# Layer-norm normalisation moved from the Activation engine to the Pool engine, and the Vector engine's row-pick sequence split into separate steps

A Trainium2 kernel in raw Bass, reviewed for correctness before it was run.

## The reference

~~~python
import numpy as np
import jax
import jax.numpy as jnp
def _softmax(x, axis=-1):
    return jax.nn.softmax(x, axis=axis)
def _gelu(x):
    return jax.nn.gelu(x, approximate=True)
def _silu(x):
    return jax.nn.silu(x)
def _sigmoid(x):
    return jax.nn.sigmoid(x)
def _layernorm(x, axis=-1, eps=1e-05):
    m = jnp.mean(x, axis=axis, keepdims=True)
    v = jnp.var(x, axis=axis, keepdims=True)
    return (x - m) / jnp.sqrt(v + eps)
def _scatter_add(tgt, idx, src, axis=0):
    return tgt.at[idx].add(src)
def _segment_sum(src, seg, n):
    return jax.ops.segment_sum(src, seg, n)
kernel_name = 'mk_flamingo_gated_d2_seqx_r4_698d0b'
def setup_inputs(seed: int=0):
    np.random.seed(seed)
    _w = jnp.asarray
    def _rec_inputs():
        import jax
        import jax.numpy as jnp
        _rk = jax.random.key(seed)
        x = 7.22e-05 + 1 * jax.random.normal(jax.random.fold_in(_rk, 1), (32, 112, 256), jnp.float32)
        _lenS = 112 - jax.random.randint(jax.random.fold_in(_rk, 7), (32,), 0, max(1, 112 // 4) + 1, jnp.int32)
        _lenS2 = 375 - jax.random.randint(jax.random.fold_in(_rk, 8), (32,), 0, max(1, 375 // 4) + 1, jnp.int32)
        _ctx_768P = jax.random.normal(jax.random.fold_in(_rk, 11), (32, 16, 192), jnp.float32)
        _ctx_768c = jax.random.dirichlet(jax.random.fold_in(_rk, 511), 0.3 * jnp.ones((16,), jnp.float32), (32, 375))
        _ctx_768t = jnp.einsum('bsk,bkd->bsd', _ctx_768c, _ctx_768P)
        _ctx_768t = _ctx_768t * jax.lax.rsqrt(jnp.mean(jnp.square(_ctx_768t)) + 1e-12) * 0.953939
        ctx_768 = -0.000191848 + 0.999787 * (_ctx_768t + 0.3 * jax.random.normal(jax.random.fold_in(_rk, 611), (32, 375, 192), jnp.float32))
        _g = jax.random.normal(jax.random.fold_in(_rk, 9001), (2, 2), jnp.float32)
        _g = jnp.sign(_g) * jnp.maximum(jnp.abs(_g), 1.0) + (_g == 0) * 1.0
        g_xattn = _g[0]
        g_ffn = _g[1]
        return (x, ctx_768, g_xattn, g_ffn)
    x, ctx_768, g_xattn, g_ffn = _rec_inputs()
    def _L0_xattn_setup():
        import jax, jax.numpy as jnp
        import numpy as np
        DIM_Q = 256
        DIM_KV = 192
        N_HEADS = 4
        def _split_heads(x):
            b, l, d = x.shape
            return x.reshape(b, l, N_HEADS, d // N_HEADS).transpose(0, 2, 1, 3)
        key = jax.random.key(seed)
        ks = jax.random.split(key, 7)
        b, lq, lkv = (4, 512, 512)
        q = jax.random.normal(ks[0], (b, lq, DIM_Q), dtype=jnp.float32)
        kv = jax.random.normal(ks[1], (b, lkv, DIM_KV), dtype=jnp.float32)
        s_q = 1.0 / np.sqrt(DIM_Q)
        s_kv = 1.0 / np.sqrt(DIM_KV)
        Wq = jax.random.normal(ks[2], (DIM_Q, DIM_Q), dtype=jnp.float32) * s_q
        Wk = jax.random.normal(ks[3], (DIM_Q, DIM_KV), dtype=jnp.float32) * s_kv
        Wv = jax.random.normal(ks[4], (DIM_Q, DIM_KV), dtype=jnp.float32) * s_kv
        Wo = jax.random.normal(ks[5], (DIM_Q, DIM_Q), dtype=jnp.float32) * s_q
        bo = jax.random.normal(ks[6], (DIM_Q,), dtype=jnp.float32) * 0.01
        return {'q': q, 'kv': kv, 'Wq': Wq, 'Wk': Wk, 'Wv': Wv, 'Wo': Wo, 'bo': bo}
    _L0_xattn_all = _L0_xattn_setup()
    _L0_xattn_in = {k: v for k, v in _L0_xattn_all.items() if k in ('Wq', 'Wk', 'Wv', 'Wo', 'bo')}
    del _L0_xattn_all
    def _L0_ffn_setup():
        import jax, jax.numpy as jnp
        import numpy as np
        ALPHA = 1.0
        key = jax.random.key(seed)
        ks = jax.random.split(key, 7)
        B, S, IN, OUT = (8, 2048, 256, 256)
        RANK, DDIM, UDIM = (4, 100, 50)
        return {'hidden_states': jax.random.normal(ks[0], (B, S, IN), dtype=jnp.float32), 'W': jax.random.normal(ks[1], (OUT, IN), dtype=jnp.float32) * 0.02, 'b': jax.random.normal(ks[2], (OUT,), dtype=jnp.float32) * 0.02, 'lora_down': jax.random.normal(ks[3], (RANK, DDIM), dtype=jnp.float32) * 0.1, 'lora_up': jax.random.normal(ks[4], (UDIM, RANK), dtype=jnp.float32) * 0.1, 'down_aux': jax.random.normal(ks[5], (DDIM, IN), dtype=jnp.float32) * 0.03, 'up_aux': jax.random.normal(ks[6], (OUT, UDIM), dtype=jnp.float32) * 0.03}
    _L0_ffn_all = _L0_ffn_setup()
    _L0_ffn_in = {k: v for k, v in _L0_ffn_all.items() if k in ('W', 'b', 'lora_down', 'lora_up', 'down_aux', 'up_aux')}
    del _L0_ffn_all
    def _L1_xattn_setup():
        import jax, jax.numpy as jnp
        import numpy as np
        B, LQ, LK = (4, 512, 512)
        D1, D2, H = (256, 192, 256)
        key = jax.random.key(seed)
        ks = jax.random.split(key, 9)
        s1, s2, sh = (1.0 / np.sqrt(D1), 1.0 / np.sqrt(D2), 1.0 / np.sqrt(H))
        return {'query': jax.random.normal(ks[0], (B, LQ, D1), jnp.float32), 'key': jax.random.normal(ks[1], (B, LK, D2), jnp.float32), 'value': jax.random.normal(ks[2], (B, LK, D2), jnp.float32), 'Wq': jax.random.normal(ks[3], (D1, H), jnp.float32) * s1, 'bq': jax.random.normal(ks[4], (H,), jnp.float32) * s1, 'Wk': jax.random.normal(ks[5], (D2, H), jnp.float32) * s2, 'bk': jax.random.normal(ks[6], (H,), jnp.float32) * s2, 'Wv': jax.random.normal(ks[7], (D2, H), jnp.float32) * s2, 'bv': jax.random.normal(ks[8], (H,), jnp.float32) * s2}
    _L1_xattn_all = _L1_xattn_setup()
    _L1_xattn_in = {k: v for k, v in _L1_xattn_all.items() if k in ('Wq', 'bq', 'Wk', 'bk', 'Wv', 'bv')}
    del _L1_xattn_all
    def _L1_ffn_setup():
        import jax, jax.numpy as jnp
        import numpy as np
        NUM_HEADS = 16
        TOP_K = 2
        key = jax.random.key(seed)
        ks = jax.random.split(key, 5)
        B, S, D, E = (4, 512, 256, 8)
        scale = 0.02
        return {'x': jax.random.normal(ks[0], (B, S, D), dtype=jnp.float32), 'W_qkv': jax.random.normal(ks[1], (D, 3 * D), dtype=jnp.float32) * scale, 'b_qkv': jnp.zeros((3 * D,), dtype=jnp.float32), 'W_gate': jax.random.normal(ks[2], (D, E), dtype=jnp.float32) * scale, 'b_gate': jnp.zeros((E,), dtype=jnp.float32), 'W_experts': jax.random.normal(ks[3], (E, D, D), dtype=jnp.float32) * scale, 'b_experts': jnp.zeros((E, D), dtype=jnp.float32)}
    _L1_ffn_all = _L1_ffn_setup()
    _L1_ffn_in = {k: v for k, v in _L1_ffn_all.items() if k in ('W_qkv', 'b_qkv', 'W_gate', 'b_gate', 'W_experts', 'b_experts')}
    del _L1_ffn_all
    return {'x': x, 'ctx_768': ctx_768, 'g_xattn': g_xattn, 'g_ffn': g_ffn, 'L0_xattn_Wq': _L0_xattn_in['Wq'], 'L0_xattn_Wk': _L0_xattn_in['Wk'], 'L0_xattn_Wv': _L0_xattn_in['Wv'], 'L0_xattn_Wo': _L0_xattn_in['Wo'], 'L0_xattn_bo': _L0_xattn_in['bo'], 'L0_ffn_W': _L0_ffn_in['W'], 'L0_ffn_b': _L0_ffn_in['b'], 'L0_ffn_lora_down': _L0_ffn_in['lora_down'], 'L0_ffn_lora_up': _L0_ffn_in['lora_up'], 'L0_ffn_down_aux': _L0_ffn_in['down_aux'], 'L0_ffn_up_aux': _L0_ffn_in['up_aux'], 'L1_xattn_Wq': _L1_xattn_in['Wq'], 'L1_xattn_bq': _L1_xattn_in['bq'], 'L1_xattn_Wk': _L1_xattn_in['Wk'], 'L1_xattn_bk': _L1_xattn_in['bk'], 'L1_xattn_Wv': _L1_xattn_in['Wv'], 'L1_xattn_bv': _L1_xattn_in['bv'], 'L1_ffn_W_qkv': _L1_ffn_in['W_qkv'], 'L1_ffn_b_qkv': _L1_ffn_in['b_qkv'], 'L1_ffn_W_gate': _L1_ffn_in['W_gate'], 'L1_ffn_b_gate': _L1_ffn_in['b_gate'], 'L1_ffn_W_experts': _L1_ffn_in['W_experts'], 'L1_ffn_b_experts': _L1_ffn_in['b_experts']}
def reference(x, ctx_768, g_xattn, g_ffn, L0_xattn_Wq, L0_xattn_Wk, L0_xattn_Wv, L0_xattn_Wo, L0_xattn_bo, L0_ffn_W, L0_ffn_b, L0_ffn_lora_down, L0_ffn_lora_up, L0_ffn_down_aux, L0_ffn_up_aux, L1_xattn_Wq, L1_xattn_bq, L1_xattn_Wk, L1_xattn_bk, L1_xattn_Wv, L1_xattn_bv, L1_ffn_W_qkv, L1_ffn_b_qkv, L1_ffn_W_gate, L1_ffn_b_gate, L1_ffn_W_experts, L1_ffn_b_experts):
    import jax
    import jax.numpy as jnp
    def _L0_xattn_ref(q, kv, Wq, Wk, Wv, Wo, bo):
        import jax, jax.numpy as jnp
        import numpy as np
        DIM_Q = 256
        DIM_KV = 192
        N_HEADS = 4
        def _split_heads(x):
            b, l, d = x.shape
            return x.reshape(b, l, N_HEADS, d // N_HEADS).transpose(0, 2, 1, 3)
        qp = q @ Wq.T
        kp = kv @ Wk.T
        vp = kv @ Wv.T
        qh, kh, vh = (_split_heads(qp), _split_heads(kp), _split_heads(vp))
        scale = (DIM_Q // N_HEADS) ** (-0.5)
        scores = jnp.einsum('bhqd,bhkd->bhqk', qh, kh) * scale
        attn = jax.nn.softmax(scores, axis=-1)
        ctx = jnp.einsum('bhqk,bhkd->bhqd', attn, vh)
        b, h, lq, hd = ctx.shape
        ctx = ctx.transpose(0, 2, 1, 3).reshape(b, lq, h * hd)
        return ctx @ Wo.T + bo
    def _L0_ffn_ref(hidden_states, W, b, lora_down, lora_up, down_aux, up_aux):
        import jax, jax.numpy as jnp
        import numpy as np
        ALPHA = 1.0
        lilora_weight = up_aux @ (lora_up @ (lora_down @ down_aux))
        base = jnp.einsum('bsi,oi->bso', hidden_states, W) + b
        delta = jnp.einsum('bsi,oi->bso', hidden_states, lilora_weight)
        return base + ALPHA * delta
    def _L1_xattn_ref(query, key, value, Wq, bq, Wk, bk, Wv, bv):
        import jax, jax.numpy as jnp
        import numpy as np
        B, LQ, LK = (4, 512, 512)
        D1, D2, H = (256, 192, 256)
        q = jnp.einsum('bqd,dh->bqh', query, Wq) + bq
        k = jnp.einsum('bkd,dh->bkh', key, Wk) + bk
        v = jnp.einsum('bkd,dh->bkh', value, Wv) + bv
        scores = jnp.einsum('bqh,bkh->bqk', q, k)
        weights = jax.nn.softmax(scores, axis=-1)
        return jnp.einsum('bqk,bkh->bqh', weights, v)
    def _L1_ffn_ref(x, W_qkv, b_qkv, W_gate, b_gate, W_experts, b_experts):
        import jax, jax.numpy as jnp
        import numpy as np
        NUM_HEADS = 16
        TOP_K = 2
        B, S, D = x.shape
        H = NUM_HEADS
        hd = D // H
        E = W_gate.shape[-1]
        qkv = (x @ W_qkv + b_qkv).reshape(B, S, 3, H, hd)
        q, k, v = (qkv[:, :, 0], qkv[:, :, 1], qkv[:, :, 2])
        attn = jnp.einsum('bqhd,bkhd->bhqk', q, k) / jnp.sqrt(jnp.asarray(hd, x.dtype))
        attn = jax.nn.softmax(attn, axis=-1)
        attn_out = jnp.einsum('bhqk,bkhd->bqhd', attn, v).reshape(B, S, D)
        gate = jax.nn.softmax(x @ W_gate + b_gate, axis=-1)
        top_g, top_i = jax.lax.top_k(gate, TOP_K)
        combine = jnp.sum(jax.nn.one_hot(top_i, E, dtype=x.dtype) * top_g[..., None], axis=2)
        expert_out = jnp.einsum('bsd,edf->bsef', x, W_experts) + b_experts
        moe_out = jnp.einsum('bsef,bse->bsf', expert_out, combine)
        return attn_out + moe_out
    x = x + jnp.tanh(g_xattn[0]) * _L0_xattn_ref(_layernorm(x, axis=-1), ctx_768, L0_xattn_Wq, L0_xattn_Wk, L0_xattn_Wv, L0_xattn_Wo, L0_xattn_bo)
    x = x + jnp.tanh(g_ffn[0]) * _L0_ffn_ref(_layernorm(x, axis=-1), L0_ffn_W, L0_ffn_b, L0_ffn_lora_down, L0_ffn_lora_up, L0_ffn_down_aux, L0_ffn_up_aux)
    x = x + jnp.tanh(g_xattn[1]) * _L1_xattn_ref(_layernorm(x, axis=-1), ctx_768, ctx_768, L1_xattn_Wq, L1_xattn_bq, L1_xattn_Wk, L1_xattn_bk, L1_xattn_Wv, L1_xattn_bv)
    x = x + jnp.tanh(g_ffn[1]) * _L1_ffn_ref(_layernorm(x, axis=-1), L1_ffn_W_qkv, L1_ffn_b_qkv, L1_ffn_W_gate, L1_ffn_b_gate, L1_ffn_W_experts, L1_ffn_b_experts)
    return x
_drawn_inputs = setup_inputs
def setup_inputs(seed=0):
    import zlib
    import numpy as np
    out = dict(_drawn_inputs(seed))
    spreads = {'g_ffn': (-1.0, 0.6),
     'L1_ffn_b_qkv': (0.0, 0.1),
     'L1_ffn_b_gate': (0.0, 0.357),
     'L1_ffn_b_experts': (0.0, 0.621)}
    factors = {'L0_xattn_bo': 3.708, 'L1_xattn_bk': 8.0}
    for name, (base, spread) in spreads.items():
        noise = np.random.default_rng([zlib.crc32(name.encode()), seed]).standard_normal(out[name].shape)
        drawn = base * np.exp(spread * noise) if base else spread * noise
        out[name] = jnp.asarray(drawn.astype(out[name].dtype))
    for name, factor in factors.items():
        out[name] = (out[name] * factor).astype(out[name].dtype)
    return out
~~~

## The kernel before

This version passed the check below.

Parts that the change does not touch are left out, as marked.

~~~python
import math
from contextlib import ExitStack
import concourse.bass as bass
from concourse import mybir
F32 = mybir.dt.float32
F16 = mybir.dt.float16
U32 = mybir.dt.uint32
ALU = mybir.AluOpType
ACT = mybir.ActivationFunctionType
AX = mybir.AxisListType
P = 128
SX = 16.0
SW = 256.0
SM = 1024.0
STAGES = 6
LAG = 9
DENSE = 4
ROOM = 34
RING = 4
SHIFT0 = math.log(16) * 8 * SX ** 2
SHIFT2 = math.log(16) * 4 * SX ** 2
EPS = 1e-5
DMA = 16
PEEL = 10
# ... lines 25 to 33 left out
def flamingo_kernel(nc, x, ctx_T, ctx_n, consts, consts16, k_init, gates, b_lin, w_lin, lora_downT, down_aux, lora_upT, up_auxT,
                    w_l1v, w_l1qT, w_l1kT, last_l1q, w_qk, w_vg, w_exp, last_rows, rows_init, sums_init, tab_init, pads, out):
    NB, LQ, D = x.shape
    _, LKP, NKC, DN = ctx_n.shape
    LK = LKP * NKC
    KD = D // P
    H0, HD0 = 4, D // 4
    H1, HD1 = 16, D // 16
    E = w_exp.shape[2]
    NG = 4
    NS = NB - DENSE
    REGION = ROOM * LQ
    LOOPED = NB + 1 - LAG
    FLUSHED = ((NS - LOOPED) * 2 * LQ + E * (LQ - 1)) // LQ
    FLUSHED = (FLUSHED + 1) // 2
    PICKS = LOOPED + FLUSHED
    NW = D + 2
    with ExitStack() as ctx:
        def sb(name, shape, dt=F32):
            return ctx.enter_context(nc.sbuf_tensor(name, shape, dt))
        def pair(name, shape):
            return sb(name + "_hi", shape, F16), sb(name + "_lo", shape, F16)
        def chain(name, steps, by=1):
            return Chain(ctx.enter_context(nc.semaphore(name)), steps, by)
        def sem(name):
            return ctx.enter_context(nc.semaphore(name))
        quad = ctx.enter_context(nc.psum_tensor("quad", [P, 4, 512], F32))
        bankD, bankC, bankB, bankE = (ctx.enter_context(nc.psum_tensor(f"bank{n}", [P, 512], F32)) for n in "DCBE")
# ... lines 62 to 76 left out
        WK, WV, WQ, WO, WF = range(5)
# ... lines 78 to 82 left out
        RANK, UDIM = lora_upT.shape[0], up_auxT.shape[0]
# ... lines 84 to 88 left out
        NQK, NVG = 2 * D, D + E
# ... lines 90 to 92 left out
        NR = D + NQK + NVG + E * D
# ... lines 94 to 103 left out
        sorted_rows = nc.dram_tensor("sorted_rows", [E * REGION + 1, NW], F32, kind="Internal").ap()
        hold = nc.dram_tensor("hold", [NB, P, 3, LK], F16, kind="Internal").ap()
        kvs = sb("kvs", [P, LK], F16)
        kc0 = sb("kc0", [P, 2, LK], F16)
        kcA, kcB, kcm = (sb(n, [P, LK], F16) for n in ("kcA", "kcB", "kcm"))
        ctn = sb("ctn", [LKP, NKC, DN])
        k_hi, k_lo = pair("k", [P, KD, LK])
        v0_hi, v0_lo = pair("v0", [LKP, NKC, H0, HD0 + 1])
        xin, x0, x1, x2 = (sb(n, [LQ, D]) for n in ("xin", "x0", "x1", "x2"))
        x3, xout = sb("x3", [LQ, D]), sb("xout", [LQ, D])
        ln_st = [sb(f"ln{n}_st", [LQ, 6]) for n in range(4)]
        ln_mv = [sb(f"ln{n}_mv", [LQ, 2]) for n in range(4)]
        ln_ve = [sb(f"ln{n}_ve", [LQ, 1]) for n in range(4)]
        ln_rs = [sb(f"ln{n}_rs", [LQ, 1]) for n in range(4)]
        ln_sh = [sb(f"ln{n}_sh", [LQ, 1]) for n in range(4)]
        xn = [sb(f"xn{n}", [LQ, D]) for n in range(4)]
        xT = [pair(f"xT{n}", [P, KD, LQ]) for n in range(4)]
        q_hi, q_lo = pair("q", [P, KD, LQ])
        mx0, m0h = sb("mx0", [LQ, P]), sb("m0h", [P, LQ], F16)
        p0T = sb("p0T", [LKP, 2, NKC, 2, LQ])
        p0_hi, p0_lo = pair("p0", [LKP, 2, NKC, 2, P])
        rec0, o0 = sb("rec0", [LQ, H0]), sb("o0", [LQ, D])
        oT_hi, oT_lo = pair("oT", [P, KD, LQ])
        qp_hi, qp_lo = pair("qp", [P, KD, LQ])
        mx1, m1h = sb("mx1", [LQ, 1]), sb("m1h", [P, LQ], F16)
        p1T = sb("p1T", [LKP, NKC, LQ])
        z = sb("z", [P, KD, LQ])
# ... lines 131 to 155 left out
        SETS = 1 + RING
# ... lines 157 to 168 left out
        A_s = chain("A_s", "ps hi lo")
        wk_s, wv_s, wqo_s = (chain(n + "_s", "hi lo") for n in ("wk", "wv0", "wqo"))
        wf_s, wqk_s, wvg_s = (chain(n + "_s", "less_last hi lo") for n in ("wf", "wqk", "wvg"))
        wex_s = [chain(f"wex{j}_s", "less_last hi lo") for j in range(NG)]
        ct_in, cn_in, x_in = chain("ct_in", "c", DMA), chain("cn_in", "c", DMA), chain("x_in", "x", DMA)
        x0_in = chain("x0_in", "x", DMA)
        held = chain("held", "c", DMA)
        fetched = chain("fetched", "c0 a_hi a_lo b m", DMA)
        stored = chain("stored", "c", DMA)
        ctT = [chain(f"ctT{n}", "hi lo") for n in range(2)]
        kps = chain("kps", "ps hi lo")
        vps = chain("vps", "ps hi lo")
        ln = [chain(f"ln{n}", "stats mean_var var_eps rstd shift xn") for n in range(4)]
        xTs = [chain(f"xT{n}s", "ps hi lo") for n in range(4)]
        qs = chain("qs", "ps hi lo")
        sh0 = [chain(f"sh0_{g}", "ps max") for g in range(2)]
        mt0 = chain("mt0", "ps copy")
        st0 = [chain(f"st0_{g}", "ps exp hi lo") for g in range(2)]
        pv0 = chain("pv0", "ps recip norm")
        ot_s = chain("ot_s", "ps hi lo")
        wo_s = chain("wo_s", "ps x1")
        f0_s = chain("f0_s", "ps x2")
        qps = chain("qps", "ps first hi lo")
        sh1 = chain("sh1", "ps max")
        mt1 = chain("mt1", "ps copy")
# ... lines 194 to 223 left out
        def at(i):
            return [i - s if 0 <= i - s < NB else None for s in range(STAGES)]
        def dense(b):
            return isinstance(b, int) and b >= NS
        def read_xT3(b):
# ... lines 229 to 253 left out
        def _(sp):
# ... lines 255 to 346 left out
            def body(a, b, c, d, e, f, t, more):
                A, B, C, DD, EE, FF = (v is not None for v in (a, b, c, d, e, f))
# ... lines 349 to 371 left out
        def _(pe):
# ... lines 373 to 666 left out
            def body(a, b, c, d, e, f, t):
                A, B, C, DD, EE, FF = (v is not None for v in (a, b, c, d, e, f))
# ... lines 669 to 715 left out
        def _(act):
# ... lines 717 to 791 left out
            def qp_first(c):
                act.wait_ge(qps.sem, qps.after("ps", c))
                if past(c - 1):
                    act.wait_ge(st1.sem, st1.after("ps", c - 1))
                act.activation(m1h[32:33, :], bankC[0:1, LQ:2 * LQ], ACT.Copy, scale=1 / SW).then_inc(qps.sem, 1)
            def max1_copy(c):
                hi(mt1, "ps", c, m1h[0:1, :], bankC[0:1, 0:LQ], 1 / SM, st1, "ps", c - 1)
            def exp1(c):
                act.wait_ge(st1.sem, st1.after("ps", c))
                if past(c - 1):
                    act.wait_ge(zs.sem, zs.after("ps", c - 1))
                act.activation(p1T[:], cols(bankC, NKC, LQ, LKP), ACT.Exp, scale=SX ** -2).then_inc(st1.sem, 1)
            def sums1_copy(c):
                hi(zs, "ps", c, z[:], cols(bankC, KD, LQ), 1.0, o1_s, "ps", c - 1)
            def qk_hi(d):
# ... lines 807 to 812 left out
                act.activation(k2_hi[:], bankD[:, 2 * LQ:4 * LQ].rearrange("p (k w) -> p k w", k=KD), ACT.Copy,
                               scale=1 / SW).then_inc(qk_s.sem, 1)
            def v2_copy(d):
                act.wait_ge(vg_s.sem, vg_s.after("ps", d))
                if past(d - 1):
                    act.wait_ge(pv2.sem, pv2.after("ps", d - 1))
                act.activation(v2_hi[:, :, 0:HD1], bankE[0:LQ, 0:D].rearrange("p (h e) -> p h e", h=H1), ACT.Copy,
                               scale=1 / SW).then_inc(vg_s.sem, 1)
            def gate_exp(d):
                act.wait_ge(vg_s.sem, vg_s.after("negmax", d))
# ... lines 823 to 859 left out
                act.wait_ge(dense_s.sem, dense_s.after("scaled", d))
                for n in range(2):
                    e = 2 * j + n
                    if past(d - 1):
                        if n == 0:
                            act.wait_ge(moe_sum[j].sem, moe_sum[j].after("odd", d - 1))
                        elif j + 1 < NG:
                            act.wait_ge(moe_sum[j + 1].sem, moe_sum[j + 1].after("even", d - 1))
                        else:
                            act.wait_ge(fin.sem, fin.after("sum", b - 1))
                    act.activation(part[:, e, :], bankE[0:LQ, n * D:(n + 1) * D], ACT.Identity, scale=cgS[:, e:e + 1])\
                        .then_inc(moe[j].sem, 1)
            def normalise(n, src, b):
                act.wait_ge(ln[n].sem, ln[n].after("shift", b))
                if past(b - 1):
                    act.wait_ge(xTs[n].sem, xTs[n].after("ps", b - 1))
                    if n == 3 and not dense(b - 1):
                        act.wait_ge(row_s.sem, row_s.after("lo", b - 1))
                w = D if n == 0 else D - 1
                act.activation(xn[n][:, 0:w], src[:, 0:w], ACT.Identity, bias=ln_sh[n][:], scale=ln_rs[n][:]).then_inc(ln[n].sem, 1)
            def xT_hi(n, b, bank, free, fstep, fb=None):
                hi(xTs[n], "ps", b, xT[n][0][:], cols(bank, KD, LQ), 1.0 if n == 3 else SX, free, fstep, b - 1 if fb is None else fb)
            def body(a, b, c, d, e, f, t):
                A, B, C, DD, EE, FF = (v is not None for v in (a, b, c, d, e, f))
                if EE: weigh_experts(0, e)
                if DD: sums1_copy(d)
                if B: xT_hi(0, b, bankB, qs, "ps")
                if EE: wex_hi_copy(2, e)
                if EE: weigh_experts(1, e)
                if EE: max2_copy(e)
                if A: wk_hi(a)
                if B: lora_t1(b)
                if EE: weigh_experts(2, e)
                if C: normalise(1, x1, c)
                if EE: exp2(0, e)
                if A: wv_hi(a)
                if EE: weigh_experts(3, e)
                if B: hi(qs, "ps", b, q_hi[:], cols(bankB, KD, LQ), 1 / SW, st0[1], "ps", b - 1)
                if EE: exp2(1, e)
                if C: xT_hi(1, c, bankC, f0_s, "ps")
                if B: lora_t2(b)
                for tile in t[0:1]: tile_copy(*tile)
                if EE: probs2_hi(1, e)
                if DD: wqk_hi_copy(d)
                if EE: probs2_hi(0, e)
                if B: max0_copy(b)
                for tile in t[0:1]: tile_out(*tile)
                if A: ctxT_hi(a)
                if DD: normalise(3, x3, d)
                if B: exp0(0, b)
                for tile in t[1:2]: tile_copy(*tile)
                if A: wqo_hi(a)
                if B: exp0(1, b)
                if B: probs0_hi(0, b)
                if C: normalise(2, x2, c)
                if B: probs0_hi(1, b)
                if C: xT_hi(2, c, bankC, qps, "ps")
                if DD: xT_hi(3, d, bankD, *read_xT3(d - 1))
                if B: wf_hi(b)
                for tile in t[1:2]: tile_out(*tile)
                if A: keys_hi(a)
                if DD: wex_hi_copy(0, d)
                if C: wex_hi_copy(3, c)
                if C: qp_first(c)
                if C: hi(qps, "first", c, qp_hi[:], cols(bankC, KD, LQ), 1 / SW, st1, "ps", c - 1)
                if DD: v2_copy(d)
                if A: normalise(0, xin, a)
                for tile in t[2:3]: tile_copy(*tile)
                if DD: gate_exp(d)
                if A: values_copy(a)
                if C: max1_copy(c)
                for tile in t[2:3]: tile_out(*tile)
                if B: out0_hi(b)
                if B: A_hi_copy(b)
                if DD: qk_hi(d)
                if C: exp1(c)
                if C: wex_hi_copy(1, c)
            iterations(act, body)
        @block.vector
        def _(dve):
            ts, stt, tt = dve.tensor_scalar, dve.scalar_tensor_tensor, dve.tensor_tensor
            def weights_lo(ch, dst, src, dst_hi):
                dve.wait_ge(ch.sem, ch.after("hi", 0))
                stt(dst, src, SW, dst_hi, ALU.mult, ALU.subtract).then_inc(ch.sem, 1)
            def wk_lo(a):
                if first(a):
# ... lines 946 to 952 left out
            def lora_add(b):
                if first(b):
                    dve.wait_ge(lora_s.sem, lora_s.after("ps", 0))
                    dve.wait_ge(wf_s.sem, wf_s.after("less_last", 0))
                    tt(lin[:, WF], lin[:, WF], bankD[:].rearrange("p (k n) -> p k n", k=KD), ALU.add).then_inc(lora_s.sem, 1)
            def wf_lo(a):
                if first(a):
# ... lines 960 to 963 left out
            def bias_o(a):
                if first(a):
                    dve.wait_ge(gated_s.sem, gated_s.after("b_o", 0))
                    dve.wait_ge(consts_in, 2 * DMA)
                    ts(stack_f[:], stack_f[:], SW, None, ALU.mult).then_inc(blin_s.sem, 1)
                    dve.wait_ge(blin_s.sem, blin_s.after("scaled", 0))
                    dve.tensor_copy(stack_h[:], stack_f[:]).then_inc(blin_s.sem, 1)
                    dve.wait_ge(blin_s.sem, blin_s.after("half", 0))
                    stt(b_o[0:2, :], stack_h[:], keep_hi_row, stack_f[:], ALU.mult, ALU.add).then_inc(blin_s.sem, 1)
            def wqk_lo_half(a):
                if first(a):
# ... lines 975 to 980 left out
            def cols(bank, k, w, rows=P):
                return bank[0:rows, 0:k * w].rearrange("p (k w) -> p k w", k=k)
            def lo(ch, b, dst, src, scale, dst_hi, free, fstep, fb):
                dve.wait_ge(ch.sem, ch.after("hi", b))
                if past(fb):
                    dve.wait_ge(free.sem, free.after(fstep, fb))
                stt(dst, src, scale, dst_hi, ALU.mult, ALU.subtract).then_inc(ch.sem, 1)
            def stats(n, src, ready, step, b):
                dve.wait_ge(ready.sem, ready.after(step, b))
                if past(b - 1):
                    dve.wait_ge(ln[n].sem, ln[n].after("mean_var", b - 1))
                dve.bn_stats(ln_st[n][:], src[:]).then_inc(ln[n].sem, 1)
            def mean_var(n, b):
                dve.wait_ge(ln[n].sem, ln[n].after("stats", b))
                dve.nop(nofuse=True)
                dve.bn_aggr(ln_mv[n][:], ln_st[n][:]).then_inc(ln[n].sem, 1)
            def ctxT_lo(n, a):
                dve.wait_ge(ct_in.sem, ct_in.after("c", a))
# ... lines 999 to 1047 left out
            def max1(c):
                dve.wait_ge(sh1.sem, sh1.after("ps", c))
                if past(c - 1):
                    dve.wait_ge(mt1.sem, mt1.after("ps", c - 1))
                dve.tensor_reduce(mx1[:], bankC[0:LQ, 0:LK], AX.X, ALU.max).then_inc(sh1.sem, 1)
            def recip1(c):
                dve.wait_ge(o1_s.sem, o1_s.after("ps", c))
# ... lines 1055 to 1063 left out
            def k2_lower(d):
# ... lines 1065 to 1067 left out
                stt(k2_lo[:], bankD[:, 2 * LQ:4 * LQ].rearrange("p (k w) -> p k w", k=KD), 1 / SW, k2_hi[:], ALU.mult,
                    ALU.subtract).then_inc(qk_s.sem, 1)
            def v2_lower(d):
                dve.wait_ge(vg_s.sem, vg_s.after("v", d))
                if past(d - 1):
                    dve.wait_ge(pv2.sem, pv2.after("ps", d - 1))
                stt(v2_lo[:, :, 0:HD1], bankE[0:LQ, 0:D].rearrange("p (h e) -> p h e", h=H1), 1 / SW, v2_hi[:, :, 0:HD1],
                    ALU.mult, ALU.subtract).then_inc(vg_s.sem, 1)
            def probs2_lo(g, d):
                dve.wait_ge(st2[g].sem, st2[g].after("hi", d))
                if past(d - 1):
                    dve.wait_ge(pv2.sem, pv2.after("ps", d - 1))
                tt(p2_lo[:, 2 * g:2 * g + 2, :, 0:LQ].rearrange("p n i q -> p (n i) q"),
                   p2T[:, 2 * g:2 * g + 2].rearrange("p n i q -> p (n i) q"),
                   p2_hi[:, 2 * g:2 * g + 2, :, 0:LQ].rearrange("p n i q -> p (n i) q"), ALU.subtract).then_inc(st2[g].sem, 1)
            def gate_logit_max(d):
                dve.wait_ge(vg_s.sem, vg_s.after("lo", d))
                if past(d - 1):
                    dve.wait_ge(vg_s.sem, vg_s.after("negmax", d - 1))
                dve.tensor_reduce(mg[:], bankE[0:LQ, D:D + E], AX.X, ALU.max).then_inc(vg_s.sem, 1)
            def gate_neg(d):
                dve.wait_ge(vg_s.sem, vg_s.after("max", d))
                if past(d - 1):
                    dve.wait_ge(vg_s.sem, vg_s.after("exp", d - 1))
                ts(ng[:], mg[:], -1 / (SX * SW), None, ALU.mult).then_inc(vg_s.sem, 1)
            def gate_max(d):
                dve.wait_ge(vg_s.sem, vg_s.after("exp", d))
                if past(d - 1):
                    dve.wait_ge(gate_s.sem, gate_s.after("weights", d - 1))
                dve.nop(nofuse=True)
                dve.max(top[:], eg[:]).then_inc(gate_s.sem, 1)
            def gate_index(d):
                dve.wait_ge(gate_s.sem, gate_s.after("top", d))
# ... lines 1101 to 1111 left out
            def gate_recip(d):
                dve.wait_ge(vg_s.sem, vg_s.after("exp", d))
                if past(d - 1):
                    dve.wait_ge(gate_s.sem, gate_s.after("weights", d - 1))
                    if dense(d - 1):
                        dve.wait_ge(dense_s.sem, dense_s.after("scaled", d - 1 - NS))
                dve.reciprocal(rsg[:], sg[:]).then_inc(rs_s.sem, 1)
            def positions(d):
                if dense(d):
                    return
                dve.wait_ge(rank_s.sem, rank_s.after("ps", d))
                if past(d - 1):
                    dve.wait_ge(spread.sem, spread.after("r1", d - 1))
                tt(ppos[:], eq[:], ranks.rearrange("p (o e) -> p o e", o=1).broadcast_to([LQ, 2, E]), ALU.mult).then_inc(rank_s.sem, 1)
                dve.wait_ge(rank_s.sem, rank_s.after("prod", d))
                with nc.allow_low_precision(reason="whole numbers below 2 ** 24"):
                    dve.tensor_reduce(pos[:], ppos[:], AX.X, ALU.add).then_inc(rank_s.sem, 1)
            def pick_two(s, counted):
                def step(name, done):
                    done.then_inc(pick_s.sem, 1)
                    dve.wait_ge(pick_s.sem, pick_s.after(name, s))
                if not past(s - 1):
                    dve.wait_ge(tables_in, 4 * DMA)
                step("key", tt(key[:, 0], counted, tab[:, 0, 0], ALU.subtract))
                step("best0", dve.tensor_reduce(best[:, 0:1], key[:, 0], AX.X, ALU.max))
                dve.nop(nofuse=True)
                step("hot0", ts(hot[:, 0], key[:, 0], best[:, 0:1], None, ALU.is_equal))
                step("tab1", stt(tab[:, 1, 0], hot[:, 0], float(LQ), tab[:, 0, 0], ALU.mult, ALU.add))
                step("key1", stt(key[:, 1], hot[:, 0], float(-LQ), key[:, 0], ALU.mult, ALU.add))
                step("best1", dve.tensor_reduce(best[:, 1:2], key[:, 1], AX.X, ALU.max))
                dve.nop(nofuse=True)
                step("hot1", ts(hot[:, 1], key[:, 1], best[:, 1:2], None, ALU.is_equal))
                last = tt(prod[:], hot[:].rearrange("p k (o e) -> p k o e", o=1).broadcast_to([1, 2, 2, E]), tab[:], ALU.mult)
                step("prod", last)
                step("tab0", stt(tab[:, 0, 0], hot[:, 1], float(LQ), tab[:, 1, 0], ALU.mult, ALU.add))
                with nc.allow_low_precision(reason="whole numbers below 2 ** 24"):
                    dve.tensor_reduce(picked[:, bass.ds(s * 4, 4)].rearrange("p (k j) -> p k j", k=2), prod[:], AX.X, ALU.add)                        .then_inc(pick_s.sem, 1)
            def pick(d):
                if not isinstance(d, int) or 4 <= d < LOOPED + 4:
                    pick_two(d - 4, ranks[0:1])
                if isinstance(d, int) and d == NS - 1:
                    dve.tensor_copy(total[:], ranks[0:1]).then_inc(total_s.sem, 1)
                    dve.tensor_copy(totf[:], ranks[0:1]).then_inc(total_s.sem, 1)
                    dve.wait_ge(total_s.sem, total_s.after("whole", 0))
                for m in {NS - 1: range(0, 2), NS: range(2, 4), NS + 1: range(4, 6), NS + 2: range(6, FLUSHED)}.get(d, ()) if isinstance(d, int) else ():
                    pick_two(LOOPED + m, totf[:])
            def max2(g, d):
                dve.wait_ge(sh2.sem, sh2.after("ps", d))
                if past(d - 1):
                    dve.wait_ge(mt2.sem, mt2.after("ps", d - 1))
                dve.tensor_reduce(mx2[:].rearrange("p (n w) -> p n w", n=4)[:, 2 * g:2 * g + 2, 0:4],
                                  quad[0:LQ, 2 * g:2 * g + 2, 0:4 * LQ].rearrange("p n (i k) -> p n i k", i=4),
                                  AX.X, ALU.max).then_inc(sh2.sem, 1)
            def norm2_sums(d):
                pv = bankD[0:LQ, 0:H1 * (HD1 + 1)].rearrange("p (h e) -> p h e", h=H1)
                dve.wait_ge(pv2.sem, pv2.after("ps", d))
                dve.reciprocal(rec2[:].rearrange("p (h o) -> p h o", o=1), pv[:, :, HD1:HD1 + 1]).then_inc(pv2.sem, 1)
            def norm2(d):
# ... lines 1170 to 1173 left out
                tt(o2[:].rearrange("p (h e) -> p h e", h=H1), pv[:, :, 0:HD1],
                   rec2[:].rearrange("p (h o) -> p h o", o=1).broadcast_to([LQ, H1, HD1]), ALU.mult)\
                    .then_inc(pv2.sem, 1)
            def xT_lo(n, b, bank, free, fstep, fb=None):
                lo(xTs[n], b, xT[n][1][:], cols(bank, KD, LQ), 1.0 if n == 3 else SX, xT[n][0][:], free, fstep, b - 1 if fb is None else fb)
            def body(a, b, c, d, e, f, t):
                A, B, C, DD, EE, FF = (v is not None for v in (a, b, c, d, e, f))
# ... lines 1181 to 1199 left out
                if DD: residual(wo_s, "x1", d, x1, bankB, x0, f0_s, "x2", 1)
                if DD: stats(1, x1, wo_s, "x1", d)
                if FF: k2_lower(f)
                if DD: mean_var(1, d)
                if FF: max2(1, f)
                if C: xT_lo(0, c, bankB, qs, "ps")
                if FF: wex_lo_half(0, f)
                if DD: A_lower(d)
                if EE: recip1(e)
                if FF: positions(f)
                if DD: wf_lo(d)
                if EE: residual(o1_s, "x3", e, x3, bankC, x2, None, None, 3)
                if FF: pick(f)
                if A: wk_lo(a)
                if FF: wex_lo_half(2, f)
                if EE: stats(3, x3, o1_s, "x3", e)
                if C: lo(qs, c, q_lo[:], cols(bankB, KD, LQ), 1 / SW, q_hi[:], st0[1], "ps", c - 1)
                if EE: mean_var(3, e)
                if DD: xT_lo(1, d, bankC, f0_s, "ps")
                if C: max0(0, c)
                if C: max0(1, c)
                if DD: residual(f0_s, "x2", d, x2, bankC, x1, o1_s, "x3", 2)
                if FF: probs2_lo(1, f)
                if FF: probs2_lo(0, f)
                if DD: stats(2, x2, f0_s, "x2", d)
# ... lines 1225 to 1241 left out
        def _(pool):
# ... lines 1243 to 1246 left out
            for n in range(1, 4):
                pool.memset(xn[n][:, D - 1:D], SX if n == 3 else 1.0).then_inc(filled, 1)
            pool.memset(m1h[:], 0.0).then_inc(filled, 1)
            pool.memset(v0_hi[:, :, :, HD0:HD0 + 1], SX).then_inc(filled, 1)
# ... lines 1251 to 1257 left out
            pool.memset(p2_hi[:].rearrange("p n i q -> p (n i) q")[:, :, LQ:P], 0.0).then_inc(filled, 1)
            pool.memset(p2_lo[:].rearrange("p n i q -> p (n i) q")[:, :, LQ:P], 0.0).then_inc(filled, 1)
            pool.wait_ge(filled, 3)
            pool.memset(mx2[:].rearrange("p (n w) -> p n w", n=4)[:, :, 4:5], -SHIFT2).then_inc(filled, 1)
            def rstd(n, b):
                pool.wait_ge(ln[n].sem, ln[n].after("mean_var", b))
                pool.nop(nofuse=True)
                pool.tensor_scalar(ln_ve[n][:], ln_mv[n][:, 1:2], EPS, SX ** -2 if n == 3 else 1.0, ALU.add, ALU.mult).then_inc(ln[n].sem, 1)
                pool.wait_ge(ln[n].sem, ln[n].after("var_eps", b))
                if first(b):
                    pool.wait_ge(consts_in, 2 * DMA)
                pool.tensor_tensor(ln_rs[n][:], ln_ve[n][:], minus_half, ALU.pow).then_inc(ln[n].sem, 1)
                pool.wait_ge(ln[n].sem, ln[n].after("rstd", b))
                pool.nop(nofuse=True)
                pool.tensor_scalar(ln_sh[n][:], ln_mv[n][:, 0:1], ln_rs[n][:], -1.0, ALU.mult, ALU.mult).then_inc(ln[n].sem, 1)
            def gate_wo(a):
                if first(a):
                    pool.wait_ge(linear_in, 2 * DMA)
                    pool.wait_ge(gates_s.sem, gates_s.after("tanh", 0))
                    pool.tensor_scalar(lin[:, WO], lin[:, WO], th[:, 0:1], None, ALU.mult).then_inc(gated_s.sem, 1)
            def gate_b_o(a):
                if first(a):
                    pool.tensor_scalar(stack_f[:], stack_f[:], th[0:2, 0:1], None, ALU.mult).then_inc(gated_s.sem, 1)
            def less(ch, w0, w1, row):
                pool.tensor_tensor(w0, w0, row, ALU.subtract)
                pool.tensor_tensor(w1, w1, row[0:P - 1], ALU.subtract).then_inc(ch.sem, 1)
            def less_wf(b):
                if first(b):
                    pool.wait_ge(wf_in, 2 * DMA)
                    less(wf_s, lin[:, WF, 0], lin[0:P - 1, WF, 1], last_f)
            def less_t2(b):
                if first(b):
                    pool.wait_ge(lora_s.sem, lora_s.after("t2", 0))
                    pool.tensor_scalar(t2d[:], t2[:], t2[:, D - 1:D], None, ALU.subtract).then_inc(lora_s.sem, 1)
            def less_l1q(b):
                if first(b):
# ... lines 1294 to 1310 left out
            def gate_wf(b):
                if first(b):
                    pool.wait_ge(lora_s.sem, lora_s.after("added", 0))
                    pool.tensor_scalar(lin[:, WF], lin[:, WF], th[:, 1:2], None, ALU.mult).then_inc(gated_s.sem, 1)
            def gate_wv(b):
                if first(b):
                    pool.wait_ge(layer1_in, 4 * DMA)
                    pool.tensor_scalar(wv1[:, :, 0:D], wv1[:, :, 0:D], th[:, 2:3], None, ALU.mult).then_inc(gated_s.sem, 1)
            def gate_wvg(b):
                if first(b):
                    pool.wait_ge(wvg_s.sem, wvg_s.after("less_last", 0))
                    pool.tensor_scalar(wvg[:, :, 0:D], wvg[:, :, 0:D], th[:, 3:4], None, ALU.mult).then_inc(gated_s.sem, 1)
            def count_rows(d):
                if dense(d):
                    return
                pool.wait_ge(rank_s.sem, rank_s.after("ps", d))
                pool.tensor_tensor(sums[:], sums[:], eq[:, 0, :], ALU.add).then_inc(sums_s.sem, 1)
                pool.wait_ge(sums_s.sem, sums_s.after("first", d))
                pool.tensor_tensor(sums[:], sums[:], eq[:, 1, :], ALU.add).then_inc(sums_s.sem, 1)
            def gate_weights(d):
                pool.wait_ge(gate_s.sem, gate_s.after("eq", d))
# ... lines 1332 to 1337 left out
                pool.nop(nofuse=True)
                pool.tensor_scalar(row_c, top[:, 0:2], rsg[:], ths[0:LQ, 0:1], ALU.mult, ALU.mult).then_inc(gate_s.sem, 1)
            def next_ids(d):
                if dense(d) or first(d):
                    return
                pool.wait_ge(spread.sem, spread.after("r1", d - 1))
                pool.nop(nofuse=True)
                pool.tensor_scalar(row_id, row_id, float(LQ), None, ALU.add).then_inc(id_s.sem, 1)
            def split_rows(d):
                if dense(d):
                    return
                pool.wait_ge(ln[3].sem, ln[3].after("xn", d))
                if past(d - 1):
                    pool.wait_ge(spread.sem, spread.after("r1", d - 1))
                pool.nop(nofuse=True)
                pool.tensor_copy(row_hi, xn[3][:]).then_inc(row_s.sem, 1)
                pool.wait_ge(row_s.sem, row_s.after("hi", d))
                pool.tensor_tensor(row_lo, xn[3][:], row_hi, ALU.subtract).then_inc(row_s.sem, 1)
# ... lines 1356 to 1367 left out
            def add_tile(k, n, u, s):
# ... lines 1369 to 1371 left out
                else:
                    pool.wait_ge(stored.sem, stored.after("c", NS - 1 if n else s + 4))
                    if past(s - 1):
                        q, v = set_of(s - 1)
# ... lines 1376 to 1379 left out
                pool.indirect_dma_start(out.rearrange("b q n -> (b q) n"),
                                        bass.IndirectOffsetOnAxis(tin[n][:, k, D + 1:D + 2].bitcast(U32), 0),
                                        ty[n][:, k, :], None, compute_op=ALU.add).then_inc(added[n].sem, DMA)
            def gate_pick(b):
                if not dense(b):
# ... lines 1385 to 1389 left out
                pool.nop(nofuse=True)
                pool.tensor_scalar(pick0[:], iota, topf[:, 0:1], top[:, 0:1], ALU.is_equal, ALU.mult).then_inc(dense_s.sem, 1)
                pool.tensor_scalar(pick1[:], iota, topf[:, 1:2], top[:, 1:2], ALU.is_equal, ALU.mult).then_inc(dense_s.sem, 1)
            def gate_combine(b):
                if not dense(b):
# ... lines 1395 to 1397 left out
                if past(d - 1):
                    pool.wait_ge(dense_s.sem, dense_s.after("scaled", d - 1))
                pool.tensor_tensor(comb[:], pick0[:], pick1[:], ALU.add).then_inc(dense_s.sem, 1)
            def gate_dense(b):
                if not dense(b):
# ... lines 1403 to 1408 left out
                pool.nop(nofuse=True)
                pool.tensor_scalar(cgS[:], comb[:], rsg[:], ths[0:LQ, 0:1], ALU.mult, ALU.mult).then_inc(dense_s.sem, 1)
            def ctxT_hi(a):
                pool.wait_ge(ct_in.sem, ct_in.after("c", a))
# ... lines 1413 to 1415 left out
                pool.nop(nofuse=True)
                pool.tensor_scalar(kvA[:, 0, :], ctf[:, 0, :], SX, 0.0, ALU.mult, ALU.add).then_inc(ctT[0].sem, 1)
            def add_experts(j, b):
                if not dense(b):
                    return
                d = b - NS
                if j == 0:
                    pool.wait_ge(o1_s.sem, o1_s.after("x3", b))
                else:
                    pool.wait_ge(moe_sum[j - 1].sem, moe_sum[j - 1].after("odd", d))
                for n, step in enumerate(("even", "odd")):
                    if n:
                        pool.wait_ge(moe_sum[j].sem, moe_sum[j].after("even", d))
                    pool.wait_ge(moe[j].sem, moe[j].after(step, d))
                    k = 2 * j + n
                    pool.tensor_tensor(part[:, k, :], part[:, k, :], part[:, k - 1, :] if k else x3[:], ALU.add).then_inc(moe_sum[j].sem, 1)
            def finish(d):
                pool.wait_ge(pv2.sem, pv2.after("norm", d))
                if dense(d):
                    pool.wait_ge(moe_sum[NG - 1].sem, moe_sum[NG - 1].after("odd", d - NS))
                else:
                    pool.wait_ge(x3b_in.sem, x3b_in.after("x", d))
                if past(d - 1):
                    pool.wait_ge(stored.sem, stored.after("c", d - 1))
                pool.tensor_tensor(xout[:], o2[:], part[:, E - 1, :] if dense(d) else x3b[:], ALU.add).then_inc(fin.sem, 1)
            def body(a, b, c, d, e, f, t):
                A, B, C, DD, EE, FF = (v is not None for v in (a, b, c, d, e, f))
                if EE: add_experts(1, e)
                if A: ctxT_hi(a)
                if B: less_wf(b)
                if A: gate_wo(a)
                if DD: less_wex(1, d)
                if B: gate_wf(b)
                if EE: split_rows(e)
                if DD: gate_wvg(d)
                if C: rstd(1, c)
                if DD: less_wqk(d)
                if DD: rstd(3, d)
                for tile in t[0:1]: add_tile(0, *tile)
                if A: gate_b_o(a)
                if C: less_wex(3, c)
                if EE: gate_weights(e)
                if C: rstd(2, c)
                if A: rstd(0, a)
                if EE: add_experts(2, e)
                if B: gate_wv(b)
                if DD: less_wex(2, d)
                if C: less_wvg(c)
                if EE: next_ids(e)
                if B: less_l1q(b)
                for tile in t[0:1]: add_tile(1, *tile)
                if EE: spread_rows(e)
                if EE: add_experts(3, e)
                for tile in t[1:2]: add_tile(0, *tile)
                if DD: gate_pick(d)
                if DD: gate_combine(d)
                if DD: gate_dense(d)
# ... lines 1473 to 1482 left out
FILLED = 18
_OUT = ((33, 112, 256), "float32")
def kernel(x, ctx_768, g_xattn, g_ffn, L0_xattn_Wq, L0_xattn_Wk, L0_xattn_Wv, L0_xattn_Wo, L0_xattn_bo, L0_ffn_W,
# ... lines 1486 to 1492 left out
    B, LQ, D = x.shape
    LK, DK = ctx_768.shape[1:]
    T = 128
# ... lines 1496 to 1505 left out
    E = L1_ffn_W_gate.shape[1]
# ... lines 1507 to 1513 left out
    consts[:, T + 4 + E:T + 4 + 3 * E] = np.tile(np.arange(E), 2)
    LKP = LK // 3
# ... lines 1516 to 1538 left out
    pads[:, D + 1] = np.tile(B * LQ + np.arange(LQ, dtype=np.uint32), 2).astype(np.uint32).view(np.float32)
# ... lines 1540 to 1579 left out
    args = {n: nc.dram_tensor("in_" + n, v.shape, mybir.dt.from_np(v.dtype), kind="ExternalInput").ap()
            for n, v in arrays.items()}
    out = nc.dram_tensor("out_x", _OUT[0], F32, kind="ExternalOutput").ap()
# ... lines 1583 to 1586 left out
~~~

## The change

The four layer-norm applications leave the Activation queue. Pool, which already computes the reciprocal deviation, now applies `(x - mean) * rstd` itself with one `tensor_scalar`, so the `shift` step and its `ln_sh` buffers go away. On the Vector engine `pick_two` becomes one function per dependent step, each waiting for its producer just before it runs. Waits between independent instructions are dropped, and the steps can later be spread between other work.

~~~diff
--- before.py
+++ after.py
@@ -114,9 +114,8 @@
         ln_st = [sb(f"ln{n}_st", [LQ, 6]) for n in range(4)]
         ln_mv = [sb(f"ln{n}_mv", [LQ, 2]) for n in range(4)]
         ln_ve = [sb(f"ln{n}_ve", [LQ, 1]) for n in range(4)]
         ln_rs = [sb(f"ln{n}_rs", [LQ, 1]) for n in range(4)]
-        ln_sh = [sb(f"ln{n}_sh", [LQ, 1]) for n in range(4)]
         xn = [sb(f"xn{n}", [LQ, D]) for n in range(4)]
         xT = [pair(f"xT{n}", [P, KD, LQ]) for n in range(4)]
         q_hi, q_lo = pair("q", [P, KD, LQ])
         mx0, m0h = sb("mx0", [LQ, P]), sb("m0h", [P, LQ], F16)
@@ -177,9 +176,9 @@
         stored = chain("stored", "c", DMA)
         ctT = [chain(f"ctT{n}", "hi lo") for n in range(2)]
         kps = chain("kps", "ps hi lo")
         vps = chain("vps", "ps hi lo")
-        ln = [chain(f"ln{n}", "stats mean_var var_eps rstd shift xn") for n in range(4)]
+        ln = [chain(f"ln{n}", "stats mean_var var_eps rstd xn") for n in range(4)]
         xTs = [chain(f"xT{n}s", "ps hi lo") for n in range(4)]
         qs = chain("qs", "ps hi lo")
         sh0 = [chain(f"sh0_{g}", "ps max") for g in range(2)]
         mt0 = chain("mt0", "ps copy")
@@ -868,16 +867,8 @@
                         else:
                             act.wait_ge(fin.sem, fin.after("sum", b - 1))
                     act.activation(part[:, e, :], bankE[0:LQ, n * D:(n + 1) * D], ACT.Identity, scale=cgS[:, e:e + 1])\
                         .then_inc(moe[j].sem, 1)
-            def normalise(n, src, b):
-                act.wait_ge(ln[n].sem, ln[n].after("shift", b))
-                if past(b - 1):
-                    act.wait_ge(xTs[n].sem, xTs[n].after("ps", b - 1))
-                    if n == 3 and not dense(b - 1):
-                        act.wait_ge(row_s.sem, row_s.after("lo", b - 1))
-                w = D if n == 0 else D - 1
-                act.activation(xn[n][:, 0:w], src[:, 0:w], ACT.Identity, bias=ln_sh[n][:], scale=ln_rs[n][:]).then_inc(ln[n].sem, 1)
             def xT_hi(n, b, bank, free, fstep, fb=None):
                 hi(xTs[n], "ps", b, xT[n][0][:], cols(bank, KD, LQ), 1.0 if n == 3 else SX, free, fstep, b - 1 if fb is None else fb)
             def body(a, b, c, d, e, f, t):
                 A, B, C, DD, EE, FF = (v is not None for v in (a, b, c, d, e, f))
@@ -889,9 +880,8 @@
                 if EE: max2_copy(e)
                 if A: wk_hi(a)
                 if B: lora_t1(b)
                 if EE: weigh_experts(2, e)
-                if C: normalise(1, x1, c)
                 if EE: exp2(0, e)
                 if A: wv_hi(a)
                 if EE: weigh_experts(3, e)
                 if B: hi(qs, "ps", b, q_hi[:], cols(bankB, KD, LQ), 1 / SW, st0[1], "ps", b - 1)
@@ -904,15 +894,13 @@
                 if EE: probs2_hi(0, e)
                 if B: max0_copy(b)
                 for tile in t[0:1]: tile_out(*tile)
                 if A: ctxT_hi(a)
-                if DD: normalise(3, x3, d)
                 if B: exp0(0, b)
                 for tile in t[1:2]: tile_copy(*tile)
                 if A: wqo_hi(a)
                 if B: exp0(1, b)
                 if B: probs0_hi(0, b)
-                if C: normalise(2, x2, c)
                 if B: probs0_hi(1, b)
                 if C: xT_hi(2, c, bankC, qps, "ps")
                 if DD: xT_hi(3, d, bankD, *read_xT3(d - 1))
                 if B: wf_hi(b)
@@ -922,9 +910,8 @@
                 if C: wex_hi_copy(3, c)
                 if C: qp_first(c)
                 if C: hi(qps, "first", c, qp_hi[:], cols(bankC, KD, LQ), 1 / SW, st1, "ps", c - 1)
                 if DD: v2_copy(d)
-                if A: normalise(0, xin, a)
                 for tile in t[2:3]: tile_copy(*tile)
                 if DD: gate_exp(d)
                 if A: values_copy(a)
                 if C: max1_copy(c)
@@ -1125,37 +1112,53 @@
                 tt(ppos[:], eq[:], ranks.rearrange("p (o e) -> p o e", o=1).broadcast_to([LQ, 2, E]), ALU.mult).then_inc(rank_s.sem, 1)
                 dve.wait_ge(rank_s.sem, rank_s.after("prod", d))
                 with nc.allow_low_precision(reason="whole numbers below 2 ** 24"):
                     dve.tensor_reduce(pos[:], ppos[:], AX.X, ALU.add).then_inc(rank_s.sem, 1)
-            def pick_two(s, counted):
-                def step(name, done):
-                    done.then_inc(pick_s.sem, 1)
-                    dve.wait_ge(pick_s.sem, pick_s.after(name, s))
-                if not past(s - 1):
+            def pick_key(counted, s):
+                if past(s - 1):
+                    dve.wait_ge(pick_s.sem, pick_s.after("picked", s - 1))
+                else:
                     dve.wait_ge(tables_in, 4 * DMA)
-                step("key", tt(key[:, 0], counted, tab[:, 0, 0], ALU.subtract))
-                step("best0", dve.tensor_reduce(best[:, 0:1], key[:, 0], AX.X, ALU.max))
+                tt(key[:, 0], counted, tab[:, 0, 0], ALU.subtract).then_inc(pick_s.sem, 1)
+            def pick_best(k, s):
+                dve.wait_ge(pick_s.sem, pick_s.after(("key", "key1")[k], s))
+                dve.tensor_reduce(best[:, k:k + 1], key[:, k], AX.X, ALU.max).then_inc(pick_s.sem, 1)
+            def pick_hot(k, s):
+                dve.wait_ge(pick_s.sem, pick_s.after(f"best{k}", s))
                 dve.nop(nofuse=True)
-                step("hot0", ts(hot[:, 0], key[:, 0], best[:, 0:1], None, ALU.is_equal))
-                step("tab1", stt(tab[:, 1, 0], hot[:, 0], float(LQ), tab[:, 0, 0], ALU.mult, ALU.add))
-                step("key1", stt(key[:, 1], hot[:, 0], float(-LQ), key[:, 0], ALU.mult, ALU.add))
-                step("best1", dve.tensor_reduce(best[:, 1:2], key[:, 1], AX.X, ALU.max))
-                dve.nop(nofuse=True)
-                step("hot1", ts(hot[:, 1], key[:, 1], best[:, 1:2], None, ALU.is_equal))
-                last = tt(prod[:], hot[:].rearrange("p k (o e) -> p k o e", o=1).broadcast_to([1, 2, 2, E]), tab[:], ALU.mult)
-                step("prod", last)
-                step("tab0", stt(tab[:, 0, 0], hot[:, 1], float(LQ), tab[:, 1, 0], ALU.mult, ALU.add))
+                ts(hot[:, k], key[:, k], best[:, k:k + 1], None, ALU.is_equal).then_inc(pick_s.sem, 1)
+            def pick_less(s):
+                dve.wait_ge(pick_s.sem, pick_s.after("hot0", s))
+                stt(tab[:, 1, 0], hot[:, 0], float(LQ), tab[:, 0, 0], ALU.mult, ALU.add).then_inc(pick_s.sem, 1)
+                stt(key[:, 1], hot[:, 0], float(-LQ), key[:, 0], ALU.mult, ALU.add).then_inc(pick_s.sem, 1)
+            def pick_prod(s):
+                dve.wait_ge(pick_s.sem, pick_s.after("hot1", s))
+                tt(prod[:], hot[:].rearrange("p k (o e) -> p k o e", o=1).broadcast_to([1, 2, 2, E]), tab[:], ALU.mult).then_inc(pick_s.sem, 1)
+            def pick_take(s):
+                dve.wait_ge(pick_s.sem, pick_s.after("prod", s))
+                stt(tab[:, 0, 0], hot[:, 1], float(LQ), tab[:, 1, 0], ALU.mult, ALU.add).then_inc(pick_s.sem, 1)
                 with nc.allow_low_precision(reason="whole numbers below 2 ** 24"):
-                    dve.tensor_reduce(picked[:, bass.ds(s * 4, 4)].rearrange("p (k j) -> p k j", k=2), prod[:], AX.X, ALU.add)                        .then_inc(pick_s.sem, 1)
-            def pick(d):
+                    dve.tensor_reduce(picked[:, bass.ds(s * 4, 4)].rearrange("p (k j) -> p k j", k=2), prod[:], AX.X, ALU.add)\
+                        .then_inc(pick_s.sem, 1)
+            def looped(d, step, *k):
                 if not isinstance(d, int) or 4 <= d < LOOPED + 4:
-                    pick_two(d - 4, ranks[0:1])
-                if isinstance(d, int) and d == NS - 1:
+                    step(*k, d - 4)
+            def pick_rest(d):
+                if not isinstance(d, int) or d < NS - 1:
+                    return
+                if d == NS - 1:
                     dve.tensor_copy(total[:], ranks[0:1]).then_inc(total_s.sem, 1)
                     dve.tensor_copy(totf[:], ranks[0:1]).then_inc(total_s.sem, 1)
                     dve.wait_ge(total_s.sem, total_s.after("whole", 0))
-                for m in {NS - 1: range(0, 2), NS: range(2, 4), NS + 1: range(4, 6), NS + 2: range(6, FLUSHED)}.get(d, ()) if isinstance(d, int) else ():
-                    pick_two(LOOPED + m, totf[:])
+                for m in {NS - 1: range(0, 2), NS: range(2, 4), NS + 1: range(4, 6), NS + 2: range(6, FLUSHED)}.get(d, ()):
+                    pick_key(totf[:], LOOPED + m)
+                    pick_best(0, LOOPED + m)
+                    pick_hot(0, LOOPED + m)
+                    pick_less(LOOPED + m)
+                    pick_best(1, LOOPED + m)
+                    pick_hot(1, LOOPED + m)
+                    pick_prod(LOOPED + m)
+                    pick_take(LOOPED + m)
             def max2(g, d):
                 dve.wait_ge(sh2.sem, sh2.after("ps", d))
                 if past(d - 1):
                     dve.wait_ge(mt2.sem, mt2.after("ps", d - 1))
@@ -1208,9 +1211,17 @@
                 if EE: recip1(e)
                 if FF: positions(f)
                 if DD: wf_lo(d)
                 if EE: residual(o1_s, "x3", e, x3, bankC, x2, None, None, 3)
-                if FF: pick(f)
+                if FF: looped(f, pick_key, ranks[0:1])
+                if FF: looped(f, pick_best, 0)
+                if FF: looped(f, pick_hot, 0)
+                if FF: looped(f, pick_less)
+                if FF: looped(f, pick_best, 1)
+                if FF: looped(f, pick_hot, 1)
+                if FF: looped(f, pick_prod)
+                if FF: looped(f, pick_take)
+                if FF: pick_rest(f)
                 if A: wk_lo(a)
                 if FF: wex_lo_half(2, f)
                 if EE: stats(3, x3, o1_s, "x3", e)
                 if C: lo(qs, c, q_lo[:], cols(bankB, KD, LQ), 1 / SW, q_hi[:], st0[1], "ps", c - 1)
@@ -1266,11 +1277,17 @@
                 pool.wait_ge(ln[n].sem, ln[n].after("var_eps", b))
                 if first(b):
                     pool.wait_ge(consts_in, 2 * DMA)
                 pool.tensor_tensor(ln_rs[n][:], ln_ve[n][:], minus_half, ALU.pow).then_inc(ln[n].sem, 1)
+            def normalise(n, src, b):
                 pool.wait_ge(ln[n].sem, ln[n].after("rstd", b))
+                if past(b - 1):
+                    pool.wait_ge(xTs[n].sem, xTs[n].after("ps", b - 1))
+                    if n == 3 and not dense(b - 1):
+                        pool.wait_ge(row_s.sem, row_s.after("lo", b - 1))
                 pool.nop(nofuse=True)
-                pool.tensor_scalar(ln_sh[n][:], ln_mv[n][:, 0:1], ln_rs[n][:], -1.0, ALU.mult, ALU.mult).then_inc(ln[n].sem, 1)
+                w = D if n == 0 else D - 1
+                pool.tensor_scalar(xn[n][:, 0:w], src[:, 0:w], ln_mv[n][:, 0:1], ln_rs[n][:], ALU.subtract, ALU.mult).then_inc(ln[n].sem, 1)
             def gate_wo(a):
                 if first(a):
                     pool.wait_ge(linear_in, 2 * DMA)
                     pool.wait_ge(gates_s.sem, gates_s.after("tanh", 0))
@@ -1448,16 +1465,20 @@
                 if B: gate_wf(b)
                 if EE: split_rows(e)
                 if DD: gate_wvg(d)
                 if C: rstd(1, c)
+                if C: normalise(1, x1, c)
                 if DD: less_wqk(d)
                 if DD: rstd(3, d)
+                if DD: normalise(3, x3, d)
                 for tile in t[0:1]: add_tile(0, *tile)
                 if A: gate_b_o(a)
                 if C: less_wex(3, c)
                 if EE: gate_weights(e)
                 if C: rstd(2, c)
+                if C: normalise(2, x2, c)
                 if A: rstd(0, a)
+                if A: normalise(0, xin, a)
                 if EE: add_experts(2, e)
                 if B: gate_wv(b)
                 if DD: less_wex(2, d)
                 if C: less_wvg(c)
~~~

## The check

The check is the build for the chip, then a run in the instruction-level simulator with its race detector on. The run must end, and the outputs must be finite and agree with the reference within bounds. The ways it can end:

A. it passes
B. a data race: two accesses to the same memory (SBUF, PSUM or DRAM) that nothing orders, a PSUM bank conflict among them
C. a semaphore race: a wait that different increments can meet, or an increment or clear that is not ordered with a wait and can change what the wait sees
D. deadlock or hang: instructions wait on each other for ever, whether the build finds the cycle, the simulator stops, or the run times out
E. NaN or inf turns up in an output or on the way
F. wrong values: finite, but they differ from the reference by more than the check allows
G. a read of memory that was never written or still holds another tile's data, or an access out of bounds
H. the build refuses the kernel: no space, an operand or instruction that the hardware rules do not allow, or a check of the builder such as low-precision accumulation
I. the chip stops the program with an error

## The review, before the run

**The `ln[n]` chain.** It shrinks from six steps to five. DVE increments `stats` and `mean_var`; Pool increments `var_eps`, `rstd` and `xn`. That is five increments per batch and n, matching the new step list. All three visible uses of `shift` and `ln_sh` are removed. Pool's `normalise` directly follows `rstd` for n = 1, 3, 2, 0, and waits `ln[n].after("rstd", b)`.

**Read after write into `normalise`.** `src` is written by a DVE residual, or by DMA for `xin`. `stats` waits for that writer, `mean_var` waits for `stats`, and Pool waits for `mean_var`. `ln_rs` is covered by the `rstd` wait. `pool.nop(nofuse=True)` stands before the instruction that reads pointer scalars, as elsewhere in the kernel.

**Overwrites.**
- `xn[n]`: the waits on `xTs[n]` "ps" of b-1, and on `row_s` "lo" for n = 3, move over unchanged. The memset column `D - 1` is disjoint for n = 1..3.
- `x1`: its next write waits `f0_s` "x2" of b-1, which needs `xT1` and therefore `xn1`. `x2` is the same through `o1_s` "x3". `x3` and `xin` rely on unseen waits, which the earlier reader also needed.
- `ln_mv` and `ln_rs`: rewritten only after `stats` of the next batch, hence after `xn`.

**Deadlock.** Pool already blocked at these places on `mean_var`. The new waits are the transposes of b-1 and the `row_s` wait.
- n = 1, 2: the residuals above already imply the transpose.
- n = 3: DVE runs `k2_lower(f)` before `mean_var(3, e)`, with f = e-1, so `xT3` of that batch was already used.
- n = 0: the transpose of b-1 needs `xn0` from Pool's preceding trip and `bankB` from `residual(wo_s, ...)`. Nothing visible makes it need Pool work after `normalise(0, ...)`.
- `row_s` "lo" of d-1 comes from `split_rows(e)`, earlier in the same Pool trip. For a dense b-1 the wait is skipped, and `split_rows` returns early.

**Lost Activation ordering.** This place deserves the least trust. `xn` used to imply that earlier Activation work had finished, and unseen PE code could have leaned on that when reusing a bank. The visible Activation helpers name their own producer and previous reader (`exp1`, `max1_copy`, `v2_copy`, `xT_hi`). First-batch order after Pool's `m1h` memset still arrives through Pool, `xn2`, PE and `qps`.

**Pick counts.** The order is still key, best0, hot0, tab1, key1, best1, hot1, prod, tab0, picked: ten increments. The chain definition is hidden, so the literal name `"picked"` cannot be confirmed.

**Pick hazards.** The Trainium skill page "VectorE: DVE Perf Modes" says a pipeline drain does not make a same-engine read after write safe, so every dependent pair needs a wait.
- `tab1` and `key1` run with no wait between them. One writes `tab[:, 1, 0]`, the other `key[:, 1]`; both only read `hot[:, 0]`.
- `pick_best(1)` waits for the `key1` count, which includes `tab1`, so `prod` sees both.
- `tab0` follows the `prod` wait, so the old `tab` values have been read. `picked` reads only `prod`.
- The next `pick_key` waits `"picked"` of s-1, which covers `tab0` and the old `prod` read.
- `best` is read as a pointer scalar after a wait and a nop.

**Pick indices.** LOOPED = 24, NS = 28, FLUSHED = 8. Looped picks cover s = 0..23 for d = 4..27. `pick_rest` covers s = 24..31 at d = 27..30, two each. `looped(f, pick_key, ranks[0:1])` passes `(counted, s)` in the right order. The s = 0 branch still waits `tables_in`. The `ranks` read stays in the same program position, after `positions(f)`.

**Numerics and legality.** `(x - mean) * rstd` equals the old affine form to rounding, and SX stays folded into `ln_ve` for n = 3. A near-tie in the top two could flip only within rounding. All operands are fp32 SBUF with matching start partitions. Pool touches no PSUM, and two pointer scalars on Pool `tensor_scalar` are already used for `pick0`.

Chances: A 79%, B 9%, C 2%, D 4%, E 1%, F 2%, G 1%, H 2%, I 0%.

Forecast: A

## The result

The version passed the check. It also gave the right result on a Trainium2 chip.

## Why

The run decides that the version passes. No earlier try and no run with a part left out is shown, so what would break it is argued from the printed code. The body of `Chain` is left out; the counts assume that `after(step, b)` is steps per batch times b, plus the place of the step.

**The `ln[n]` chain.** Five names remain, and five increments per batch remain: DVE gives `stats` and `mean_var`, Pool gives `var_eps`, `rstd` and `xn`. Had `shift` stayed in the string while its instruction was removed, each batch would have fallen one increment short. The wait of `normalise` for `rstd` of batch 0 is for count 4, which would still be met. `split_rows` would then wait for six with five given, a count that only a later batch's increment could reach.

**`ln_mv` and `ln_rs` under a new reader.** `normalise` reads both as pointer scalars, behind `pool.wait_ge(ln[n].sem, ln[n].after("rstd", b))` and a nop. `bn_aggr` of batch b waits for count 5b + 1. Only `stats` of b and the five steps of every earlier batch can supply that, so `xn` of b-1 has run before `ln_mv` is rewritten. `ln_rs` is rewritten after `var_eps` of b, count 5b + 3, by the same argument.

**The same count seen from the other side.** `stats` of b itself waits only for `mean_var` of b-1 on this chain. If it could run before `xn` of b-1, its increment could meet a wait meant for `xn`.
- For n = 1 and 2 the residual holds it back. `x1` names `f0_s` "x2" and `x2` names `o1_s` "x3" as the reader to wait for, and both come after the use of the transposed `xn`.
- For n = 3, `k2_lower(f)` stands before `residual(o1_s, "x3", e, ...)` in the DVE trip, with f = e-1. The split of `k2` needs `xT3` of f, hence `xn3` of f. This also keeps the read of `x3` in `normalise` clear of the next write.
- For n = 0 the load of `xin` is in lines left out, so only the run speaks for it.

**`xn[n]` used again.** The waits for `xTs[n]` "ps" and for `row_s` "lo" of b-1 moved with the instruction. For n = 1 to 3 the order above already keeps Pool from overwriting `xn` while PE still transposes it, even without the first. `split_rows` keeps its wait for `xn` although producer and reader are now both on Pool. The width `D - 1` for n = 1 to 3 also moved; a width of `D` would have overwritten the constant set by the memset.

**The pick sequence.** Ten increments in the old order remain. The old code waited right after nine of the ten. The new code waits before each reader, and two places carry the weight:
- `tab1` and `key1` run with no wait between them; neither reads what the other writes, and `pick_best(1)` waits for the later count.
- `pick_take` has no wait after writing `tab[:, 0, 0]`. The next `pick_key` reads it, and now waits `pick_s.after("picked", s - 1)`, the last count of the round. Without that wait nothing printed would order the read of `tab` for `key` after that write where `pick_rest` runs two rounds back to back.

`pick_rest` walks s = 24 to 31, after the looped 0 to 23, so no s is skipped or repeated.

**Numbers.** `(x - mean) * rstd` is the old `x * rstd - mean * rstd`, rounded in another order.

**Not settled.** Whether Activation's lost wait on Pool mattered anywhere cannot be read from the printed lines; the race detector found nothing. That Pool cannot block for ever at `normalise(0, ...)` also rests on the run. Any gain in time was not measured in what is shown.

## On a chip

A simulator pass may leave open whether real engines deliver fresh data where one instruction reads what an earlier one on the same engine wrote; the Trainium skill, "GPSIMD Engine Reference", reports stale reads on trn2 when a Pool instruction reads partitions that another core wrote in the Pool instruction just before, with no wait between them. In the printed code, `normalise` waits for `rstd` and works partition by partition, and each dependent pick step waits for its producer. The chip run gave the right result, which supports this for that run but does not prove that every timing is safe.

## The review in hindsight

The forecast was right. Two steps decided it: the count of the `ln[n]` chain against its five increments, and the check that the next `pick_key` waits for "picked", which "covers `tab0` and the old `prod` read".

The line on `ln_mv` and `ln_rs`, "rewritten only after `stats` of the next batch, hence after `xn`", is correct but skips its reason. On this chain `stats` waits only for `mean_var` of b-1, so the "hence" needs the count 5b + 1, or the residuals. The related question was not asked: whether `stats` of b could be counted in place of `xn` of b-1. The printed residuals and `k2_lower` answer it for n = 1 to 3.

The review also left `x3` to "unseen waits", though its own deadlock paragraph came close: it puts `k2_lower(f)` before `mean_var(3, e)`, and the code puts it before the residual that rewrites `x3` as well.

The worry about Activation's lost ordering was reasonable and was answered only by the run, as far as a run can answer it. The doubt about the literal name "picked" was settled by the pass.

## What to carry to other kernels

When an instruction moves to another engine, carry over every wait for the old readers of its output, and recount the chain's steps against the increments that remain. Then check that no engine can give the next batch's increment before this batch's last one, because a count does not say who raised it. When waits move from after the writer to before the reader, look at the last write of a round and find the wait in the next round that covers it. The Trainium skill, "VectorE: DVE Perf Modes", says the pipeline drain does not do this for a same-engine read after write.
